# A change to a kernel

A Trainium2 kernel in Tile. Each change is traced through the code before it is run; then its result is given, and at the end why.

## The kernel

This version passes the check below. Parts that the changes do not touch are left out, as marked.

~~~python
from contextlib import ExitStack
import concourse.bass as bass
import concourse.tile as tile
from concourse import mybir
from concourse.bass import ts
from concourse.masks import make_identity
from concourse._compat import with_exitstack
F32 = mybir.dt.float32
AF = mybir.ActivationFunctionType
ALU = mybir.AluOpType
AX = mybir.AxisListType
P = 128
EPS = 1e-5
NEG = -1e30
@with_exitstack
def kernel_body(ctx: ExitStack, tc: tile.TileContext, a: dict, out: bass.AP):
    nc = tc.nc
    x = a["x"]
    B, T, D = x.shape
    NT = B * T
    KC = D // P
    SUP = 512
    NS = NT // SUP
    Q = SUP // P
    GRP = 2048
    NG = NT // GRP
    GB = GRP // T
    SG = GRP // SUP
    H1 = a["W1T"].shape[1]
    HC = H1 // P
    NL = a["WihT"].shape[0]
    G4 = a["WihT"].shape[2]
    NM = G4 // P
    assert T == 64 and D == 256 and NT % GRP == 0
    def rows(t):
        return t.rearrange("b t d -> (b t) d").rearrange("(s q p) d -> s p q d", p=P, q=Q)
    x_r, out_r = rows(x), rows(out)
    ctx.enter_context(tc.manual_schedule())
    const = ctx.enter_context(tc.tile_pool(name="const", bufs=1))
    psum = ctx.enter_context(tc.tile_pool(name="psum", bufs=8, space=bass.MemoryType.PSUM))
    lns = ctx.enter_context(tc.tile_pool(name="lns", bufs=3))
    dram = ctx.enter_context(tc.tile_pool(name="dram", bufs=1, space=bass.MemoryType.DRAM))
    hpool = ctx.enter_context(tc.tile_pool(name="hpool", bufs=1))
    lstm = ExitStack()
    lwb = lstm.enter_context(tc.tile_pool(name="lwb", bufs=1))
    def other_end(name, bufs):
        scope = ExitStack()
        return scope, scope.enter_context(tc.tile_pool(name=name, bufs=bufs, side="right"))
# ... lines 49 to 51 left out
    def bank():
        return psum.tile([P, 512], F32, tag="ps", name="ps")
    def load_const(name, src, shape, pool=const, queue=nc.sync):
        t = pool.tile(shape, F32, tag=name, name=name)
        queue.dma_start(t, src)
        return t
    def row_bcast(name, src, n, pool=const, queue=nc.sync):
        return load_const(name, bass.AP(tensor=src.tensor, offset=src.offset, ap=[[0, P], [1, n]]),
                          [P, n], pool, queue)
    def weight(name, src, pool=const, queue=nc.sync):
        k, m = src.shape
        return load_const(name, src.rearrange("(c p) m -> p c m", p=P), [P, k // P, m], pool, queue)
    ident = const.tile([P, P], F32, tag="ident", name="ident")
    make_identity(nc, ident)
    ones = first.tile([P, P], F32, tag="ones", name="ones")
    nc.gpsimd.memset(ones, 1.0)
    mhalf = const.tile([P, 8], F32, tag="mhalf", name="mhalf")
    nc.gpsimd.memset(mhalf, -0.5)
    def block_diag(name, src):
        t = first.tile([P, P], F32, tag=name, name=name)
        nc.vector.memset(t, 0.0)
        for r in range(0, P, T):
            nc.scalar.dma_start(t[r : r + T, r : r + T], src)
        return t
# ... lines 76 to 79 left out
    warm = const.tile([P, 1], F32, tag="warm", name="warm")
    nc.scalar.activation(warm, mhalf[:, 0:1], AF.Relu)
    con = {}
    def more_constants():
        con["wg1"] = weight("wg1", a["Wg1"], first)
        con["bg1"] = load_const("bg1", a["bg1"], [P, KC], first)
        con["bih"] = load_const("bih", a["bih"], [P, NL, NM])
        con["bhh"] = load_const("bhh", a["bhh"], [P, NL, NM])
        con["bn1"] = load_const("bn1", a["bn1"], [P, 3, HC])
        con["bn2"] = load_const("bn2", a["bn2"], [P, 3, KC])
        con["w1"] = weight("w1", a["W1T"])
    lbias = const.tile([P, NL, NM], F32, tag="lbias", name="lbias")
    rs_col = const.tile([P, 1], F32, tag="rs_col", name="rs_col")
    rsb = first.tile([P, D], F32, tag="rsb", name="rsb")
    rs_row = first.tile([P, P], F32, tag="rs_row", name="rs_row")
    ahT = const.tile([P, P], F32, tag="ahT", name="ahT")
    deg = const.tile([P, 4], F32, tag="deg", name="deg")
    adj3 = const.tile([P, 3, P], F32, tag="adj3", name="adj3")
    smask = const.tile([P, P], F32, tag="smask", name="smask")
    def row_sums():
        nc.vector.reduce_sum(rs_col, adj_bd, axis=AX.X)
        nc.vector.tensor_scalar_mul(rsb, bg0, rs_col)
        ps = bank()
        nc.tensor.matmul(ps[:, :P], ones, adjT_bd, start=True, stop=True)
        nc.vector.tensor_copy(rs_row, ps[:, :P])
    def adjacencies():
        nc.vector.tensor_add(lbias, con["bih"], con["bhh"])
        scr = first.tile([P, P], F32, tag="scr", name="scr")
# ... lines 108 to 116 left out
        dd = first.tile([P, P], F32, tag="dd", name="dd")
# ... lines 118 to 123 left out
        nc.gpsimd.affine_select(smask, adj_bd, pattern=[[-1, P]], base=0, channel_multiplier=1,
                                compare_op=ALU.is_ge, fill=NEG)
        nc.vector.memset(smask[T:P, 0:T], NEG)
        return dd
    def normalize(dd):
        ps = bank()
        nc.tensor.matmul(ps[:, :P], ones, dd, start=True, stop=True)
        nc.vector.scalar_tensor_tensor(ahT, ahT, deg[:, 3:4], ps[:, :P], op0=ALU.mult, op1=ALU.mult)
    def bcast_q(t):
        return t[:, None, :].to_broadcast([P, Q, t.shape[1]])
    def norm_of(pool, src):
        st = pool.tile([P, Q, 6], F32, tag="ln_st", name="ln_st")
        mv = pool.tile([P, Q, 2], F32, tag="ln_mv", name="ln_mv")
        rn = pool.tile([P, 2, Q], F32, tag="ln_rn", name="ln_rn")
        for q in range(Q):
            nc.vector.bn_stats(st[:, q, :], src[:, q, :])
            nc.vector.bn_aggr(mv[:, q, :], st[:, q, :])
        nc.vector.tensor_scalar_add(rn[:, 0, :], mv[:, :, 1], EPS)
        nc.gpsimd.tensor_tensor(rn[:, 0, :], rn[:, 0, :], mhalf[:, :Q], ALU.pow)
        nc.vector.scalar_tensor_tensor(rn[:, 1, :], mv[:, :, 0], -1.0, rn[:, 0, :],
                                       op0=ALU.mult, op1=ALU.mult)
        return rn
    def normalize_relu(h, src, rn):
        for q in range(Q):
            nc.scalar.activation(h[:, q, :], src[:, q, :], AF.Relu,
                                 bias=rn[:, 1, q : q + 1], scale=rn[:, 0, q : q + 1])
    def layernorm_relu(pool, src, tag="ln_h", bufs=None):
        rn = norm_of(pool, src)
        h = pool.tile([P, Q, D], F32, tag=tag, name=tag, bufs=bufs)
        normalize_relu(h, src, rn)
        return h
    def aggregate(pool, h, mT, tag, bufs=None):
        g = pool.tile([P, KC, SUP], F32, tag=tag, name=tag, bufs=bufs)
        for c in range(KC):
            p_ = bank()
            for q in range(Q):
                nc.tensor.matmul(p_[:, ts(q, P)], h[:, q, ts(c, P)], mT, start=True, stop=True)
            nc.vector.tensor_copy(g[:, c, :], p_)
        return g
    def to_token_major(src, add, dst):
        for q2 in range(0, Q, 2):
            p_ = bank().rearrange("p (q d) -> p q d", q=2)
            for q in range(2):
                for c in range(KC):
                    nc.tensor.transpose(p_[:, q, ts(c, P)], src(c, q2 + q), ident)
            nc.vector.tensor_add(dst[:, q2 : q2 + 2, :], add[:, q2 : q2 + 2, :], p_)
    hT = [(hpool if g < NG - 1 else hlast).tile([P, KC, GRP], F32, tag=f"hT{g}", name=f"hT{g}")
          for g in range(NG)]
    def place(s):
        return hbuf[s // SG], (s % SG) * SUP
    def graphs(s, c):
        v = hT[s // SG][:, c, :].rearrange("p (t b) -> p b t", b=GB)
        b = (s % SG) * (SUP // T)
        return v[:, b : b + SUP // T, :]
    def pipelined(gens, skew, live=()):
        gens, live, r = list(gens), list(live), 0
        while gens or live:
            if gens and r % skew == 0:
                live.insert(0, gens.pop(0))
            live = [g for g in live if next(g, "end") != "end"]
            r += 1
    A11, A12, A21, A22, S1, S2, S4 = range(7)
    S3 = A21
    OF = (None, A11, A12, S4, A22, S1, S2, S3)
    def load_lstm(src, tag, pool):
        w = pool.tile([P, 7, 4, P], F32, tag=tag, name=tag)
        v = src.rearrange("(c p) (g h m) -> h c p g m", p=P, g=4, m=P)
        for h in range(2):
            for c in range(2):
                nc.sync.dma_start(w[:, 2 * h + c], v[h, c])
        return w
    def weight_sums(w):
        g = nc.gpsimd
        g.tensor_add(w[:, S1], w[:, A21], w[:, A22])
        g.tensor_sub(w[:, S2], w[:, S1], w[:, A11])
        g.tensor_sub(w[:, S3], w[:, A11], w[:, A21])
        g.tensor_sub(w[:, S4], w[:, A12], w[:, S2])
    GATES = (("i", 0, AF.Sigmoid), ("g", 2, AF.Tanh), ("f", 1, AF.Sigmoid), ("o", 3, AF.Sigmoid))
    with tc.tile_pool(name="pa", bufs=2) as pa, tc.tile_pool(name="pax", bufs=3) as pax:
        def graph_part(s):
            xt = pax.tile([P, Q, D], F32, tag="xt", name="xt")
# ... lines 205 to 223 left out
            h1 = pa.tile([P, Q, D], F32, tag="h1", name="h1")
# ... lines 225 to 236 left out
            for o in range(KC):
# ... lines 238 to 241 left out
                t = pa.tile([P, SUP], F32, tag="h2", name="h2")
# ... lines 243 to 250 left out
    x1d = [dram.tile([P, Q, D], F32, tag=f"x1d{s}", name=f"x1d{s}") for s in range(NS)]
    pb, front, early = [], ExitStack(), [None] * 3
    def zslot(s, c):
        g, c0 = place(s)
        return g[:, c, c0 : c0 + SUP] if c < KC else zb[s][:, c - KC, :]
    def yslot(s, o):
        n, c = {(0, 0): (0, 0), (1, 1): (0, 1), (1, 0): (1, 1), (0, 1): (1, 0)}[s % 2, o]
        return zslot(s - s % 2 + n, c)
    def first_product(s):
        xt = pb[0].tile([P, Q, D], F32, tag="xt", name="xt")
# ... lines 261 to 263 left out
        hs = pb[0].tile([P, KC * SUP], F32, tag="hs", name="hs")
# ... lines 265 to 270 left out
        rn = norm_of(lns, xt)
# ... lines 272 to 276 left out
        ag = aggregate(pb[0], h, ahT, "ag", 2)
# ... lines 278 to 290 left out
    lg = lstm.enter_context(tc.tile_pool(name="lg", bufs=1))
    lh1 = lstm.enter_context(tc.tile_pool(name="lh1", bufs=1))
    even_state = ExitStack()
    lh0 = even_state.enter_context(tc.tile_pool(name="lh0", bufs=1))
    events = []
    def at(t, fn, *args):
        events.append((t, len(events), fn, args))
    def wide(v):
        return v.rearrange("p (w b) -> p w b", b=GB)
    def cols(blk, c, p, j):
        g, w0, n = blk
        v = hT[g][:, c, :].rearrange("p (t b) -> p t b", b=GB)
        return v[:, w0 * p + j : (w0 + n - 1) * p + j + 1 : p, :]
    def pairs_of(p):
        nw = T // p
        per = 512 // GB
        nblk = -(-nw // per)
        cut = [i * nw // nblk for i in range(nblk + 1)]
        parts = [(w0, w1 - w0) for w0, w1 in zip(cut, cut[1:])]
        if nblk % 2 == 0 and nw % nblk == 0:
            return [[(g, *w) for w in parts[k : k + 2]] for g in range(NG)
                    for k in range(0, nblk, 2)]
        return [[(g + d, *w) for d in range(2)] for g in range(0, NG, 2) for w in parts]
    def input_sums(st, j):
        b = [[cols(blk, c, st["p"], j) for c in range(KC)] for blk in st["blk"]]
        t = st["tx"] = []
        for k in range(4):
            t.append(wide(lg.tile([P, 512], F32, tag=f"tx{k}", name="tx")[:, : st["N"]]))
            yield nc.vector.tensor_sub(t[k], *((b[1][0], b[0][0]), (b[1][1], t[0]),
                                               (b[1][1], b[1][0]), (b[0][1], t[1 % len(t)]))[k])
    def state(st, n, h_of_o, last, j):
        o, tanh_c = (r["G"] for r in h_of_o)
        if last:
            for c in range(KC):
                nc.vector.tensor_mul(cols(st["blk"][n], c, st["p"], j),
                                     wide(o[:, n, c, : st["N"]]), wide(tanh_c[:, n, c, : st["N"]]))
            return
        if n == 0:
            st["h"] = st["pool"].tile([P, 2, KC, 512], F32, tag="h", name="h")
        nc.vector.tensor_mul(st["h"][:, n, :, : st["N"]], o[:, n, :, : st["N"]],
                             tanh_c[:, n, :, : st["N"]])
    def state_sums(st, engine):
        N = st["N"]
        t = st["th"] = st["pool"].tile([P, 3, 512], F32, tag="th", name="th")
        h = st["h"][:, :, :, :N]
        yield engine.tensor_sub(t[:, 0, :N], h[:, 1, 0], h[:, 0, 0])
        yield engine.tensor_sub(t[:, 1, :N], h[:, 1, 1], t[:, 0, :N])
        yield engine.tensor_sub(h[:, 1, 0], h[:, 1, 1], h[:, 1, 0])
        yield engine.tensor_sub(t[:, 2, :N], h[:, 0, 1], t[:, 1, :N])
    def gate(t0, st, j, l, w, gi, fn):
        N = st["N"]
# ... lines 342 to 358 left out
        def slot(n, hc):
            return r["G"][:, n, hc, :N]
        def new():
            r["G"] = lg.tile([P, 2, KC, 512], F32, tag="gate", name="gate", bufs=5)
        def act(n, hc, bank_=None):
            m = gi * KC + hc
            to = r["G"][:, :, hc, :N] if n is None else slot(n, hc)
            nc.scalar.activation(to, r[bank_][:, :N] if bank_ else to, fn,
                                 bias=lbias[:, l, m : m + 1])
        def add(n, hc, bank_):
            nc.vector.tensor_add(slot(n, hc), slot(n, hc), r[bank_][:, :N])
        def copy(op, n, hc, bank_):
            op(slot(n, hc), r[bank_][:, :N])
        at(t0 - 0.01, new)
# ... lines 373 to 382 left out
        at(t0 + 13.2, act, None, 0)
        at(t0 + 14.2, act, 0, 1, "a")
        return r, t0 + 15
    def both(fn, st, *tiles):
        def one(n):
            fn(*((t["G"] if isinstance(t, dict) and "G" in t else st["c"])[:, n, :, : st["N"]]
                 for t in tiles))
        return one
    def tanh_of(o_, c):
        nc.scalar.activation(o_, c, AF.Tanh)
    def step(t0, st, j, last, l, w, short_next):
        p = st["p"]
        u = 1 / 1.72 if j else 1 / 0.86
        sums = input_sums(st, j)
        for k in (-0.7, 0.1, 6.3, 7.1):
            at(t0 + k, next, sums)
        g, end, t = {}, {}, t0
        for name, gi, fn in GATES:
            if j or name != "f":
                g[name], end[name] = gate(t, st, j, l, w, gi, fn)
                t += 7
        if j == 0:
            def new_cell():
                st["c"] = st["pool"].tile([P, 2, KC, 512], F32, tag="cell", name="cell")
            e = end["g"]
            at(e - 0.01, new_cell)
            for n in range(2):
                at(e + 0.1 * n, both(nc.gpsimd.tensor_mul, st, "c", g["i"], g["g"]), n)
            squash, g["t"] = both(tanh_of, st, g["g"], "c"), g["g"]
            ready = e + 3.5 * u, e + 6.0 * u
            h_at = t + 13.3
        else:
            mul = both(nc.gpsimd.tensor_mul, st, g["g"], g["i"], g["g"])
            keep = both(nc.gpsimd.tensor_mul, st, "c", g["f"], "c")
            plus = both(nc.gpsimd.tensor_add, st, "c", "c", g["g"])
            keep_, plus_ = keep, plus
            e, when, h_at = end["f"], (0, 6 * u, 11 * u), t + 8.6
            if short_next:
                keep_ = both(nc.vector.tensor_mul, st, "c", g["f"], "c")
                plus_ = both(nc.vector.tensor_add, st, "c", "c", g["g"])
                when, h_at = (0.4, 11.0, 12.0), t + 14.3
            for n in range(2):
                at(end["g"] + 0.1 * n, mul, n)
                at(e + when[0] * n, (keep, keep_)[n], n)
                at(e + when[0] * n + 0.1, (plus, plus_)[n], n)
            squash, g["t"] = both(tanh_of, st, g["f"], "c"), g["f"]
            ready = e + when[1], e + when[2]
        for n in range(2):
            at(ready[n], squash, n)
            at(h_at + 0.8 * n, state, st, n, (g["o"], g["t"]), last, j)
        if not last:
            sums = state_sums(st, nc.vector if j else nc.gpsimd)
            for k in range(4):
                at(h_at + 1.6 + k * 0.8, next, sums)
        return t
    wt = {l: ([], []) for l in range(NL)}
    def load(l, which):
        src, tag = (a["WihT"], "wih") if which == 0 else (a["WhhT"], "whh")
        wt[l][which].append(load_lstm(src[l], tag, lwb if which or l % 2 else lwa))
    t = 0.0
    wt[0][0].append(wih0[0])
    for p in range(1, NL + 1):
        l = p - 1
        if p < NL:
            at(t + 7.5, load, l + 1, 0)
            at(t + (40 if p == 1 else 64), lambda l=l: weight_sums(wt[l + 1][0][0]))
        if p > 1:
            at(t + 7.5, load, l, 1)
        whh_due = p > 1
        pairs = pairs_of(p)
        for k in range(0, len(pairs), 2):
            sts = [{"blk": blk, "N": blk[0][2] * GB, "p": p, "pool": pool}
                   for blk, pool in zip(pairs[k : k + 2], (lh0, lh1))]
            for j in range(p):
                for st in sts:
                    if j and whh_due:
                        whh_due = False
                        at(t - 6, lambda l=l: weight_sums(wt[l][1][0]))
                    turn = j == p - 1 and 1 < p < NL and k + 2 >= len(pairs)
                    t = step(t, st, j, j == p - 1, l, wt[l], turn)
    t -= 28
    def make_room():
        even_state.close()
        odd_weights.close()
        pb.append(front.enter_context(tc.tile_pool(name="pb", bufs=3, side="right",
                                                   reuse_waits="tile")))
    def begin(s):
        early[s] = first_product(s)
        next(early[s])
    at(t + 8.4, make_room)
    for s, times in enumerate(((10.5, 12.5, 16.5, 28.3), (11.5, 22.3, 26.2, 31), (13, 33, 36.5))):
        at(t + times[0], begin, s)
        for when in times[1:]:
            at(t + when, lambda s: next(early[s]), s)
    for _, _, fn, args in sorted(events, key=lambda e: e[:2]):
        fn(*args)
    lstm.close()
    def bn_coeffs(pool, co, stats, c0, c1, prm, name):
        n = c1 - c0
        mv = pool.tile([P, n, 2], F32, tag=f"{name}mv{c0}", name=f"{name}mv")
        for c in range(n):
            nc.vector.bn_aggr(mv[:, c, :], stats[:, c0 + c, :, :].rearrange("p s k -> p (s k)"))
        scale, shift, v = (co[:, k, c0:c1] for k in range(3))
        nc.vector.tensor_scalar_add(v, mv[:, :, 1], EPS)
        nc.gpsimd.tensor_tensor(v, v, mhalf[:, :n], ALU.pow)
        nc.vector.tensor_mul(scale, v, prm[:, 1, c0:c1])
        nc.vector.tensor_mul(shift, mv[:, :, 0], scale)
        nc.vector.tensor_sub(shift, prm[:, 2, c0:c1], shift)
    co1 = const.tile([P, 3, HC], F32, tag="co1", name="co1")
    co2 = const.tile([P, 3, KC], F32, tag="co2", name="co2")
    spare = ctx.enter_context(tc.tile_pool(name="spare", bufs=1, reuse_waits="tile"))
    hbuf = [spare.tile([P, KC, GRP], F32, tag="hS", name="hS"), *hT]
    with tc.tile_pool(name="pz", bufs=1, reuse_waits="tile") as pz:
        w2 = pz.tile([P, 7, 2, P], F32, tag="w2", name="w2")
        for o in range(2):
            for c in range(2):
                nc.sync.dma_start(w2[:, 2 * o + c], a["W2T"].rearrange(
                    "(k c p) (o m) -> o c p k m", c=2, p=P, m=P)[o, c])
        zb = [pz.tile([P, HC - KC, SUP], F32, tag=f"z{s}", name=f"z{s}") for s in range(NS)]
        st1 = pz.tile([P, HC, NS, 6], F32, tag="st1", name="st1")
        st2 = pz.tile([P, KC, NS, 6], F32, tag="st2", name="st2")
        gens = [*early, *(first_product(s) for s in range(3, NS))]
        next(gens[3])
        next(gens[0])
        pipelined(gens[4:], 1, gens[3::-1])
        front.close()
        last.close()
        late = ctx.enter_context(tc.tile_pool(name="late", bufs=1, side="right", reuse_waits="tile"))
        wl2 = [weight(f"wl2_{k}", a["W"][k], late) for k in range(3)]
        bl2 = row_bcast("bl2", a["bias"], D, late)
        wqk = late.tile([P, KC, D], F32, tag="wqk", name="wqk")
        wvo = late.tile([P, KC, D], F32, tag="wvo", name="wvo")
        wqkv = weight("wqkv", a["Wqkv"], late)
        wo = weight("wo", a["Wo"], late)
        events = []
        def second_product(i, tp):
            t0 = 7.0 * i
            tt, banks = {}, {}
            def z(n, c):
                return zslot(2 * i + n, c)
            def relu(n, c):
                if i == 0 and n == 1 and c % 2 == 0:
                    nc.vector.tensor_scalar(z(n, c), z(n, c), co1[:, 0, c : c + 1],
                                            co1[:, 1, c : c + 1], op0=ALU.mult, op1=ALU.add)
                    nc.vector.tensor_scalar_max(z(n, c), z(n, c), 0.0)
                else:
                    nc.scalar.activation(z(n, c), z(n, c), AF.Relu, bias=co1[:, 1, c : c + 1],
                                         scale=co1[:, 0, c : c + 1])
            def sums(name, k, engine):
                if name != "T3" and name not in tt:
                    tt[name] = tp.tile([P, 2, SUP], F32, tag=name, name=name)
                b11, b21, b12, b22 = (z(n, 2 * k + c) for n in range(2) for c in range(2))
                if name == "T1":
                    engine.tensor_sub(tt["T1"][:, k], b12, b11)
                elif name == "T2":
                    engine.tensor_sub(tt["T2"][:, k], b22, tt["T1"][:, k])
                elif name == "T3":
                    engine.tensor_sub(b12, b22, b12)
                else:
                    engine.tensor_sub(tt["T4"][:, k], b21, tt["T2"][:, k])
            def product(name, j, ks=(0, 1)):
                new = name not in banks
                if new:
                    banks[name] = bank()
                for k in ks:
                    x_ = (z(0, 2 * k), z(0, 2 * k + 1), z(1, 2 * k + 1),
                          *(tt[v][:, k] if v in tt else None for v in ("T4", "T1", "T2")),
                          z(1, 2 * k))[j - 1]
                    nc.tensor.matmul(banks[name], w2[:, OF[j], k, :], x_, start=(new and k == 0),
                                     stop=(k == 1), skip_group_check=True)
            def evict(to, o, name):
                nc.scalar.activation(to, banks[name], AF.Identity, bias=con["bn2"][:, 0, o : o + 1])
            def add(to, src, name):
                nc.vector.tensor_add(to, src, banks[name])
            def y(n, o):
                return yslot(2 * i + n, o)
            def stats(n, o):
                nc.vector.bn_stats(st2[:, o, 2 * i + n, :], y(n, o))
            def at(t, fn, *args):
                events.append((t0 + t, len(events), fn, args))
            for k, (n, c) in enumerate(((0, 1), (0, 0), (0, 3), (0, 2), (1, 0), (1, 2), (1, 1), (1, 3))):
                at((-6.3, -5.8, -5.3, -4.4, -3.9, -3.4, -2.4, -1.9)[k], relu, n, c)
            for k, engine in enumerate((nc.vector, nc.gpsimd if i else nc.vector)):
                for name, t in (("T1", -2.8), ("T2", 0.1), ("T3", 0.6), ("T4", 1.6)):
                    at(t, sums, name, k, engine)
            for t, name, j in ((0, "c", 2), (1, "a", 1), (3, "b", 5), (5, "a", 6), (9, "a", 7),
                               (11, "b", 3), (13, "a", 4)):
                if i == 0 and t < 2:
                    at(t, product, name, j, (0,))
                    at(t + 1.1, product, name, j, (1,))
                else:
                    at(t, product, name, j)
            at(2.2, lambda: evict(y(0, 0), 0, "a"))
            at(3.1, lambda: add(y(0, 0), y(0, 0), "c"))
            at(3.6, stats, 0, 0)
            at(4, lambda: evict(y(1, 1), 1, "b"))
            at(6, lambda: evict(tt["T2"][:, 0], 0, "a"))
            at(10, lambda: add(y(1, 1), y(1, 1), "a"))
            at(10.5, stats, 1, 1)
            at(12, lambda: add(y(1, 0), tt["T2"][:, 0], "b"))
            at(12.5, stats, 1, 0)
            at(14.2, lambda: evict(y(0, 1), 1, "a"))
            at(15, stats, 0, 1)
        with tc.tile_pool(name="tp", bufs=2, reuse_waits="tile") as tp:
            for i in range(NS // 2):
                second_product(i, tp)
            for _, _, fn, args in sorted(events, key=lambda e: e[:2]):
                fn(*args)
        bn_coeffs(lns, co2, st2, 0, KC, con["bn2"], "bn2")
        wT = late.tile([P, 3 * KC, D], F32, tag="wT", name="wT")
        for k in range(3):
            p_ = bank().rearrange("p (d c) -> p d c", d=KC)
            for d in range(KC):
                for c in range(KC):
                    nc.tensor.transpose(p_[:, d, ts(c, P)], wqkv[:, c, ts(k * KC + d, P)], ident)
            nc.scalar.copy(wT[:, k * KC : (k + 1) * KC, :], p_)
        def weight_product(left, right, to):
            p_ = bank().rearrange("p (c m) -> p c m", c=KC)
            for c in range(KC):
                for d in range(KC):
                    nc.tensor.matmul(p_[:, c, :], wT[:, left * KC + d, ts(c, P)], right[:, d, :],
                                     start=(d == 0), stop=(d == KC - 1))
            nc.scalar.copy(to, p_)
        weight_product(0, wT[:, KC : 2 * KC, :], wqk)
    with tc.tile_pool(name="pc", bufs=2, reuse_waits="tile") as pc, \
            tc.tile_pool(name="pc1", bufs=1, reuse_waits="tile") as pc1:
        def rest(s):
            x1 = pc.tile([P, Q, D], F32, tag="x1", name="x1")
            nc.sync.dma_start(x1, x1d[s])
            y = [yslot(s, c) for c in range(KC)]
            for c in range(KC):
                nc.vector.tensor_scalar(y[c], y[c], co2[:, 0, c : c + 1], co2[:, 1, c : c + 1],
                                        op0=ALU.mult, op1=ALU.add)
            yield
            x2 = pc.tile([P, Q, D], F32, tag="x2", name="x2")
            to_token_major(lambda c, q: y[c][:, ts(q, P)], x1, x2)
            if s == 0:
                weight_product(2, wo, wvo)
            h = layernorm_relu(pc, x2)
            nc.gpsimd.tensor_add(x2, x2, bcast_q(bl2))
            yield
            ag = pc1.tile([P, KC, 3, SUP], F32, tag="ag3", name="ag3")
            for c in range(KC):
                for q2 in range(0, Q, 2):
                    half = [bank()[:, : 6 * T].rearrange("p (q k n) -> p q k n", q=2, k=3)
                            for _ in range(2)]
                    for q in range(2):
                        for b in range(2):
                            r = slice(b * T, (b + 1) * T)
                            nc.tensor.matmul(half[b][:, q], h[r, q2 + q, ts(c, P)], adj3[r, :, r],
                                             start=True, stop=True)
                    for b in range(2):
                        copy = nc.vector.tensor_copy if b else nc.scalar.copy
                        to = ag[:, c, :, q2 * P : (q2 + 2) * P].rearrange("p k (q n) -> p q k n", q=2)
                        copy(to[:, :, :, b * T : (b + 1) * T], half[b])
            yield
            x3 = pc.tile([P, Q, D], F32, tag="x3", name="x3", bufs=4)
            for q2 in range(0, Q, 2):
                p_ = bank().rearrange("p (q d) -> p q d", q=2)
                for q in range(2):
                    for n in range(3 * KC):
                        c, k = divmod(n, 3)
                        nc.tensor.matmul(p_[:, q, :], ag[:, c, k, ts(q2 + q, P)], wl2[k][:, c, :],
                                         start=(n == 0), stop=(n == 3 * KC - 1))
                nc.vector.tensor_add(x3[:, q2 : q2 + 2, :], x2[:, q2 : q2 + 2, :], p_)
            h = layernorm_relu(pc, x3, "ln_h3")
            yield
            h3T = pc.tile([P, KC, SUP], F32, tag="h3T", name="h3T")
            for c in range(KC):
                p_ = bank()
                for q in range(Q):
                    nc.tensor.transpose(p_[:, ts(q, P)], h[:, q, ts(c, P)], ident)
                nc.vector.tensor_copy(h3T[:, c, :], p_)
            yield
            qk = pc1.tile([P, KC, SUP], F32, tag="qk", name="qk")
            for o in range(KC):
                p_ = bank()
                for c in range(KC):
                    nc.tensor.matmul(p_, wqk[:, c, ts(o, P)], h3T[:, c, :],
                                     start=(c == 0), stop=(c == KC - 1))
                nc.scalar.copy(qk[:, o, :], p_)
            hw = pc.tile([P, Q, D], F32, tag="hw", name="hw")
            for q2 in range(0, Q, 2):
                p_ = bank().rearrange("p (q d) -> p q d", q=2)
                for q in range(2):
                    for c in range(KC):
                        nc.tensor.matmul(p_[:, q, :], h3T[:, c, ts(q2 + q, P)], wvo[:, c, :],
                                         start=(c == 0), stop=(c == KC - 1))
                nc.scalar.copy(hw[:, q2 : q2 + 2, :], p_)
            yield
            p_ = bank()
            for q in range(Q):
                for c in range(KC):
                    nc.tensor.matmul(p_[:, ts(q, P)], qk[:, c, ts(q, P)], h3T[:, c, ts(q, P)],
                                     start=(c == 0), stop=(c == KC - 1))
            sc = pc1.tile([P, Q, P], F32, tag="sc", name="sc")
            nc.vector.scalar_tensor_tensor(sc, p_.rearrange("p (q n) -> p q n", q=Q), D ** -0.5,
                                           bcast_q(smask), op0=ALU.mult, op1=ALU.add)
            mx = pc.tile([P, 3, Q], F32, tag="mx", name="mx", bufs=3)
            nc.vector.tensor_reduce(mx[:, 0, :], sc, AX.X, ALU.max, negate=True)
            for q in range(Q):
                nc.scalar.activation(sc[:, q, :], sc[:, q, :], AF.Exp, bias=mx[:, 0, q : q + 1],
                                     accum_out=mx[:, 1, q : q + 1])
            yield
            p_ = bank()
            for q in range(Q):
                nc.tensor.transpose(p_[:, ts(q, P)], sc[:, q, :], ident)
            eT = pc1.tile([P, SUP], F32, tag="eT", name="eT")
            nc.vector.tensor_copy(eT, p_)
            nc.vector.reciprocal(mx[:, 2, :], mx[:, 1, :])
            yield
            for q2 in range(0, Q, 2):
                p_ = bank().rearrange("p (q d) -> p q d", q=2)
                for q in range(2):
                    nc.tensor.matmul(p_[:, q, :], eT[:, ts(q2 + q, P)], hw[:, q2 + q, :],
                                     start=True, stop=True)
                for q in range(2):
                    nc.vector.scalar_tensor_tensor(x3[:, q2 + q, :], p_[:, q, :],
                                                   mx[:, 2, q2 + q : q2 + q + 1],
                                                   x3[:, q2 + q, :], op0=ALU.mult, op1=ALU.add)
            nc.sync.dma_start(out_r[s], x3)
            yield
        pipelined(map(rest, range(NS)), 2)
def kernel(x, adj, L0_gnn_Wg0, L0_gnn_bg0, L0_gnn_Wg1, L0_gnn_bg1, L0_gnn_Wih, L0_gnn_Whh,
           L0_gnn_bih, L0_gnn_bhh, L1_gnn_W1, L1_gnn_b1, L1_gnn_g1, L1_gnn_be1, L1_gnn_W2,
           L1_gnn_b2, L1_gnn_g2, L1_gnn_be2, L2_gnn_W, L2_gnn_bias, L3_gnn_Wqkv, L3_gnn_Wo):
    import numpy as np
    import concourse.bacc as bacc
    from concourse.bass_utils import run_bass_kernel_spmd as run
    def cols(v):
        v = np.asarray(v)
        v = v.reshape(*v.shape[:-1], -1, P)
        return np.moveaxis(v, -1, 0)
    laid = {
        "x": x, "adj": adj, "adjT": np.asarray(adj).T,
        "Wg0": L0_gnn_Wg0, "bg0": L0_gnn_bg0, "Wg1": L0_gnn_Wg1, "bg1": cols(L0_gnn_bg1),
        "WihT": np.asarray(L0_gnn_Wih).transpose(0, 2, 1),
        "WhhT": np.asarray(L0_gnn_Whh).transpose(0, 2, 1),
        "bih": cols(L0_gnn_bih), "bhh": cols(L0_gnn_bhh),
        "W1T": np.asarray(L1_gnn_W1).T, "W2T": np.asarray(L1_gnn_W2).T,
        "bn1": cols(np.stack([L1_gnn_b1, L1_gnn_g1, L1_gnn_be1])),
        "bn2": cols(np.stack([L1_gnn_b2, L1_gnn_g2, L1_gnn_be2])),
        "W": L2_gnn_W, "bias": L2_gnn_bias, "Wqkv": L3_gnn_Wqkv, "Wo": L3_gnn_Wo,
    }
    nc = bacc.Bacc("TRN2", target_bir_lowering=False, num_devices=1)
    arrays, aps = {}, {}
    for name, v in laid.items():
        v = np.ascontiguousarray(v)
        arrays[f"in_{name}_dram"] = v
        aps[name] = nc.dram_tensor(f"in_{name}_dram", v.shape, mybir.dt.from_np(v.dtype),
                                   kind="ExternalInput").ap()
    out = nc.dram_tensor("out_dram", x.shape, F32, kind="ExternalOutput").ap()
    with tile.TileContext(nc) as tc:
        kernel_body(tc, aps, out)
    r = run(nc, [arrays], core_ids=[0])
    return r.results[0]["out_dram"]
~~~

## The check

Each version is built for the chip and then run in the instruction-level simulator with its race detector on. The run must end, and the outputs must be finite and agree with the reference within bounds. A version can fail by a data race, a semaphore race, a deadlock, NaN or inf, wrong values, a read of memory that it has not written, or a refusal by the build. The simulator fills memory that was never written with NaN and refuses most reads of bytes that still belong to an earlier tile. Tile gives a tile its slot at its first write; tiles of one tag take their slots in the order in which the code first writes them, while other ready work may be reordered; a deadlock over slots is found when the kernel is built.

## Change 1, to the kernel above

~~~diff
--- before.py
+++ after.py
@@ -511,6 +511,7 @@
         wl2 = [weight(f"wl2_{k}", a["W"][k], late) for k in range(3)]
         bl2 = row_bcast("bl2", a["bias"], D, late)
         wqk = late.tile([P, KC, D], F32, tag="wqk", name="wqk")
+        aqk = late.tile([P, 7, P], F32, tag="aqk", name="aqk")
         wvo = late.tile([P, KC, D], F32, tag="wvo", name="wvo")
         wqkv = weight("wqkv", a["Wqkv"], late)
         wo = weight("wo", a["Wo"], late)
@@ -604,105 +605,251 @@
                                      start=(d == 0), stop=(d == KC - 1))
             nc.scalar.copy(to, p_)
         weight_product(0, wT[:, KC : 2 * KC, :], wqk)
+        for o in range(2):
+            for c in range(2):
+                nc.gpsimd.tensor_copy(aqk[:, 2 * o + c, :], wqk[:, c, ts(o, P)])
+        weight_sums(aqk)
+    PERIOD, HALF = 52.5, SUP // 2
+    NP = NS // 2
     with tc.tile_pool(name="pc", bufs=2, reuse_waits="tile") as pc, \
             tc.tile_pool(name="pc1", bufs=1, reuse_waits="tile") as pc1:
-        def rest(s):
-            x1 = pc.tile([P, Q, D], F32, tag="x1", name="x1")
-            nc.sync.dma_start(x1, x1d[s])
+        events = []
+        def rest(s, at, only_pair, t_T, t_G, t_W, t_h, t_QH, t_S, t_soft, t_E, t_O, end):
+            first_, v = s == 0, {}
             y = [yslot(s, c) for c in range(KC)]
-            for c in range(KC):
+            def two(p_):
+                return p_.rearrange("p (q d) -> p q d", q=2)
+            def q2s(k):
+                return slice(2 * k, 2 * k + 2)
+            def load():
+                v["x1"] = pc.tile([P, Q, D], F32, tag="x1", name="x1")
+                nc.sync.dma_start(v["x1"], x1d[s])
+            def affine(c):
                 nc.vector.tensor_scalar(y[c], y[c], co2[:, 0, c : c + 1], co2[:, 1, c : c + 1],
                                         op0=ALU.mult, op1=ALU.add)
-            yield
-            x2 = pc.tile([P, Q, D], F32, tag="x2", name="x2")
-            to_token_major(lambda c, q: y[c][:, ts(q, P)], x1, x2)
-            if s == 0:
-                weight_product(2, wo, wvo)
-            h = layernorm_relu(pc, x2)
-            nc.gpsimd.tensor_add(x2, x2, bcast_q(bl2))
-            yield
-            ag = pc1.tile([P, KC, 3, SUP], F32, tag="ag3", name="ag3")
-            for c in range(KC):
-                for q2 in range(0, Q, 2):
-                    half = [bank()[:, : 6 * T].rearrange("p (q k n) -> p q k n", q=2, k=3)
-                            for _ in range(2)]
-                    for q in range(2):
-                        for b in range(2):
-                            r = slice(b * T, (b + 1) * T)
-                            nc.tensor.matmul(half[b][:, q], h[r, q2 + q, ts(c, P)], adj3[r, :, r],
-                                             start=True, stop=True)
+            def turn(k):
+                if k == 0:
+                    v["x2"] = pc.tile([P, Q, D], F32, tag="x2", name="x2")
+                v["T"] = two(bank())
+                for q in range(2):
+                    for c in range(KC):
+                        nc.tensor.transpose(v["T"][:, q, ts(c, P)], y[c][:, ts(2 * k + q, P)], ident)
+            def turned(k):
+                nc.vector.tensor_add(v["x2"][:, q2s(k)], v["x1"][:, q2s(k)], v["T"])
+            def norm(src, tag, halves, t_rows, t_relu):
+                def new():
+                    v["st"] = pc.tile([P, Q, 6], F32, tag="ln_st", name="ln_st", bufs=4)
+                    v["mv"] = pc.tile([P, Q, 2], F32, tag="ln_mv", name="ln_mv", bufs=4)
+                    v["rn"] = pc.tile([P, 2, Q], F32, tag="ln_rn", name="ln_rn", bufs=4)
+                    v[tag] = pc.tile([P, Q, D], F32, tag=tag, name=tag)
+                def stats(q):
+                    nc.vector.bn_stats(v["st"][:, q, :], v[src][:, q, :])
+                    nc.vector.bn_aggr(v["mv"][:, q, :], v["st"][:, q, :])
+                def root(qs):
+                    rn = v["rn"][:, 0, qs]
+                    nc.vector.tensor_scalar_add(rn, v["mv"][:, qs, 1], EPS)
+                    nc.gpsimd.tensor_tensor(rn, rn, mhalf[:, : qs.stop - qs.start], ALU.pow)
+                def shift(qs):
+                    nc.vector.scalar_tensor_tensor(v["rn"][:, 1, qs], v["mv"][:, qs, 0], -1.0,
+                                                   v["rn"][:, 0, qs], op0=ALU.mult, op1=ALU.mult)
+                def relu(q):
+                    nc.scalar.activation(v[tag][:, q, :], v[src][:, q, :], AF.Relu,
+                                         bias=v["rn"][:, 1, q : q + 1], scale=v["rn"][:, 0, q : q + 1])
+                at(t_rows[0] - 0.01, new)
+                for q in range(Q):
+                    at(t_rows[q // 2] + 0.6 * (q % 2), stats, q)
+                for k, qs in enumerate((q2s(0), q2s(1)) if halves else (slice(0, Q),)):
+                    at(t_relu[k] - 1.5, root, qs)
+                    at(t_relu[k] - 0.1, shift, qs)
+                    for q in range(qs.start, qs.stop):
+                        at(t_relu[k] + 0.6 * (q - qs.start), relu, q)
+            def biased():
+                nc.gpsimd.tensor_add(v["x2"], v["x2"], bcast_q(bl2))
+            def graphs3(c, k):
+                if "ag" not in v:
+                    v["ag"] = pc.tile([P, KC, 3, SUP], F32, tag="ag3", name="ag3")
+                half = [bank()[:, : 6 * T].rearrange("p (q k n) -> p q k n", q=2, k=3)
+                        for _ in range(2)]
+                for q in range(2):
                     for b in range(2):
-                        copy = nc.vector.tensor_copy if b else nc.scalar.copy
-                        to = ag[:, c, :, q2 * P : (q2 + 2) * P].rearrange("p k (q n) -> p q k n", q=2)
-                        copy(to[:, :, :, b * T : (b + 1) * T], half[b])
-            yield
-            x3 = pc.tile([P, Q, D], F32, tag="x3", name="x3", bufs=4)
-            for q2 in range(0, Q, 2):
-                p_ = bank().rearrange("p (q d) -> p q d", q=2)
+                        r = slice(b * T, (b + 1) * T)
+                        nc.tensor.matmul(half[b][:, q], v["h2"][r, 2 * k + q, ts(c, P)], adj3[r, :, r],
+                                         start=True, stop=True)
+                for b in range(2):
+                    copy = nc.vector.tensor_copy if b else nc.scalar.copy
+                    to = v["ag"][:, c, :, 2 * k * P : (2 * k + 2) * P]
+                    copy(to.rearrange("p k (q n) -> p q k n", q=2)[:, :, :, b * T : (b + 1) * T], half[b])
+            def weigh(k):
+                p_ = v["W"] = two(bank())
                 for q in range(2):
                     for n in range(3 * KC):
-                        c, k = divmod(n, 3)
-                        nc.tensor.matmul(p_[:, q, :], ag[:, c, k, ts(q2 + q, P)], wl2[k][:, c, :],
-                                         start=(n == 0), stop=(n == 3 * KC - 1))
-                nc.vector.tensor_add(x3[:, q2 : q2 + 2, :], x2[:, q2 : q2 + 2, :], p_)
-            h = layernorm_relu(pc, x3, "ln_h3")
-            yield
-            h3T = pc.tile([P, KC, SUP], F32, tag="h3T", name="h3T")
-            for c in range(KC):
+                        c, m = divmod(n, 3)
+                        nc.tensor.matmul(p_[:, q, :], v["ag"][:, c, m, ts(2 * k + q, P)],
+                                         wl2[m][:, c, :], start=(n == 0), stop=(n == 3 * KC - 1))
+            def weighed(k):
+                if k == 0:
+                    v["x3"] = pc.tile([P, Q, D], F32, tag="x3", name="x3", bufs=4)
+                nc.vector.tensor_add(v["x3"][:, q2s(k)], v["x2"][:, q2s(k)], v["W"])
+            def h3(c):
+                if c == 0:
+                    v["h3T"] = pc.tile([P, KC, SUP], F32, tag="h3T", name="h3T")
                 p_ = bank()
                 for q in range(Q):
-                    nc.tensor.transpose(p_[:, ts(q, P)], h[:, q, ts(c, P)], ident)
-                nc.vector.tensor_copy(h3T[:, c, :], p_)
-            yield
-            qk = pc1.tile([P, KC, SUP], F32, tag="qk", name="qk")
-            for o in range(KC):
+                    nc.tensor.transpose(p_[:, ts(q, P)], v["h3"][:, q, ts(c, P)], ident)
+                v["h", c] = p_
+            def h3_copy(c):
+                nc.vector.tensor_copy(v["h3T"][:, c, :], v["h", c])
+            def b_(c, n):
+                return v["h3T"][:, c, ts(n, HALF)]
+            def qsum(k):
+                if k == 1:
+                    v["t"] = pc1.tile([P, 5, HALF], F32, tag="tq", name="tq")
+                t = v["t"]
+                nc.vector.tensor_sub(t[:, k], *(None, (b_(0, 1), b_(0, 0)), (b_(1, 1), t[:, 1]),
+                                                (b_(1, 1), b_(0, 1)), (b_(1, 0), t[:, 2]))[k])
+            def c_(o, n):
+                return v["qk"][:, o, ts(n, HALF)]
+            def qproduct(name, j):
+                new = ("q", name) not in v
+                if new:
+                    v["q", name] = bank()[:, :HALF]
+                if "qk" not in v:
+                    v["qk"] = pc1.tile([P, KC, SUP], F32, tag="qk", name="qk")
+                x_ = (b_(0, 0), b_(1, 0), b_(1, 1), *(v["t"][:, k] for k in (4, 1, 2, 3)))[j - 1]
+                nc.tensor.matmul(v["q", name], aqk[:, OF[j], :], x_, start=new,
+                                 stop=(name, j) in (("a", 4), ("b", 3), ("c", 2)), skip_group_check=True)
+            def qcopy(o, n, name):
+                nc.scalar.copy(c_(o, n), v["q", name])
+            def qadd(o, n, name):
+                nc.vector.tensor_add(c_(o, n), c_(o, n), v["q", name])
+            def qdirect(o):
+                if o == 0:
+                    v["qk"] = pc1.tile([P, KC, SUP], F32, tag="qk", name="qk")
                 p_ = bank()
                 for c in range(KC):
-                    nc.tensor.matmul(p_, wqk[:, c, ts(o, P)], h3T[:, c, :],
+                    nc.tensor.matmul(p_, wqk[:, c, ts(o, P)], v["h3T"][:, c, :],
                                      start=(c == 0), stop=(c == KC - 1))
-                nc.scalar.copy(qk[:, o, :], p_)
-            hw = pc.tile([P, Q, D], F32, tag="hw", name="hw")
-            for q2 in range(0, Q, 2):
-                p_ = bank().rearrange("p (q d) -> p q d", q=2)
+                nc.scalar.copy(v["qk"][:, o, :], p_)
+            def hv(q):
+                if q == 0:
+                    v["hw"] = pc.tile([P, Q, D], F32, tag="hw", name="hw")
+                if q % 2 == 0:
+                    v["H"] = two(bank())
+                for c in range(KC):
+                    nc.tensor.matmul(v["H"][:, q % 2, :], v["h3T"][:, c, ts(q, P)], wvo[:, c, :],
+                                     start=(c == 0), stop=(c == KC - 1))
+            def hv_copy(k):
+                nc.scalar.copy(v["hw"][:, q2s(k)], v["H"])
+            def scores():
+                v["S"] = bank()
+                for q in range(Q):
+                    for c in range(KC):
+                        nc.tensor.matmul(v["S"][:, ts(q, P)], v["qk"][:, c, ts(q, P)],
+                                         v["h3T"][:, c, ts(q, P)], start=(c == 0), stop=(c == KC - 1))
+            def masked():
+                v["sc"] = pc1.tile([P, Q, P], F32, tag="sc", name="sc")
+                nc.vector.scalar_tensor_tensor(v["sc"], v["S"].rearrange("p (q n) -> p q n", q=Q),
+                                               D ** -0.5, bcast_q(smask), op0=ALU.mult, op1=ALU.add)
+            def largest():
+                v["mx"] = pc.tile([P, 3, Q], F32, tag="mx", name="mx")
+                nc.vector.tensor_reduce(v["mx"][:, 0, :], v["sc"], AX.X, ALU.max, negate=True)
+            def exps(q):
+                nc.scalar.activation(v["sc"][:, q, :], v["sc"][:, q, :], AF.Exp,
+                                     bias=v["mx"][:, 0, q : q + 1], accum_out=v["mx"][:, 1, q : q + 1])
+            def turn_e(qs):
+                if qs.start == 0:
+                    v["eT"] = pc1.tile([P, SUP], F32, tag="eT", name="eT")
+                v["E"] = bank()
+                for q in range(qs.start, qs.stop):
+                    nc.tensor.transpose(v["E"][:, ts(q, P)], v["sc"][:, q, :], ident)
+            def turned_e(qs):
+                c = slice(qs.start * P, qs.stop * P)
+                nc.vector.tensor_copy(v["eT"][:, c], v["E"][:, c])
+                nc.vector.reciprocal(v["mx"][:, 2, qs], v["mx"][:, 1, qs])
+            def attend(k):
+                v["O", k] = two(bank())
                 for q in range(2):
-                    for c in range(KC):
-                        nc.tensor.matmul(p_[:, q, :], h3T[:, c, ts(q2 + q, P)], wvo[:, c, :],
-                                         start=(c == 0), stop=(c == KC - 1))
-                nc.scalar.copy(hw[:, q2 : q2 + 2, :], p_)
-            yield
-            p_ = bank()
+                    nc.tensor.matmul(v["O", k][:, q, :], v["eT"][:, ts(2 * k + q, P)],
+                                     v["hw"][:, 2 * k + q, :], start=True, stop=True)
+            def attended(k):
+                for q in range(2 * k, 2 * k + 2):
+                    nc.vector.scalar_tensor_tensor(v["x3"][:, q, :], v["O", k][:, q % 2, :],
+                                                   v["mx"][:, 2, q : q + 1], v["x3"][:, q, :],
+                                                   op0=ALU.mult, op1=ALU.add)
+                if end:
+                    nc.sync.dma_start(out_r[s, :, q2s(k)], v["x3"][:, q2s(k)])
+                elif k:
+                    nc.sync.dma_start(out_r[s], v["x3"])
+            at(t_T - 8, load)
+            for c in range(KC):
+                at(t_T - 2 + 0.6 * c, affine, c)
+            for k in range(2):
+                at(t_T + 0.45 * k, turn, k)
+                at(t_T + 0.45 * k + 0.01, turned, k)
+            if first_:
+                norm("x2", "h2", True, (t_T + 0.455, t_T + 1.8), (t_T + 3.2, t_T + 4.6))
+                at(t_T + 7, biased)
+            else:
+                norm("x2", "h2", False, (t_T + 1.5, t_T + 2.8), (t_T + 6,))
+                at(t_T + 9, biased)
+            for k in range(4):
+                at(t_G + 0.8 * k, graphs3, *((k % 2, k // 2) if first_ else (k // 2, k % 2)))
+            for k in range(2):
+                at(t_W[k], weigh, k)
+                at(t_W[k] + 5.3, weighed, k)
+            norm("x3", "h3", False, (t_W[0] + 5.8, t_W[1] + 5.8), (t_W[1] + 8.8,))
+            for c in range(KC):
+                at(t_h + 0.45 * c, h3, c)
+                at(t_h + 0.45 * (c + 1), h3_copy, c)
+            if not end:
+                for k in range(1, 5):
+                    at(t_h + 1.1 + 0.35 * k, qsum, k)
+                u = 0.43
+                for k, (name, j) in ((0, ("c", 2)), (1, ("a", 1)), (4, ("b", 5)), (5, ("a", 6)),
+                                     (8, ("b", 3)), (9, ("a", 7)), (13, ("a", 4))):
+                    at(t_QH + k * u, qproduct, name, j)
+                for q, k in enumerate((2, 6, 10, 14)):
+                    at(t_QH + k * u, hv, q)
+                at(t_QH + 2 * u, qcopy, 0, 0, "a")
+                at(t_QH + 3 * u, qadd, 0, 0, "c")
+                at(t_QH + 5.1 * u, qcopy, 1, 1, "b")
+                at(t_QH + 6.1 * u, qcopy, 0, 1, "a")
+                at(t_QH + 8 * u, hv_copy, 0)
+                at(t_QH + 10.1 * u, qadd, 1, 1, "a")
+                at(t_QH + 10.2 * u, qadd, 0, 1, "b")
+                at(t_QH + 14.1 * u, qcopy, 1, 0, "a")
+                at(t_QH + 16 * u, hv_copy, 1)
+            else:
+                for o in range(KC):
+                    at(t_QH[0] + 1.7 * o, qdirect, o)
+                for q in range(Q):
+                    at(t_QH[1 + q], hv, q)
+                for k in range(2):
+                    at(t_QH[2 + 2 * k] + 0.75, hv_copy, k)
+            at(t_S, scores)
+            at(t_S + 2, masked)
+            at(t_soft, largest)
             for q in range(Q):
-                for c in range(KC):
-                    nc.tensor.matmul(p_[:, ts(q, P)], qk[:, c, ts(q, P)], h3T[:, c, ts(q, P)],
-                                     start=(c == 0), stop=(c == KC - 1))
-            sc = pc1.tile([P, Q, P], F32, tag="sc", name="sc")
-            nc.vector.scalar_tensor_tensor(sc, p_.rearrange("p (q n) -> p q n", q=Q), D ** -0.5,
-                                           bcast_q(smask), op0=ALU.mult, op1=ALU.add)
-            mx = pc.tile([P, 3, Q], F32, tag="mx", name="mx", bufs=3)
-            nc.vector.tensor_reduce(mx[:, 0, :], sc, AX.X, ALU.max, negate=True)
-            for q in range(Q):
-                nc.scalar.activation(sc[:, q, :], sc[:, q, :], AF.Exp, bias=mx[:, 0, q : q + 1],
-                                     accum_out=mx[:, 1, q : q + 1])
-            yield
-            p_ = bank()
-            for q in range(Q):
-                nc.tensor.transpose(p_[:, ts(q, P)], sc[:, q, :], ident)
-            eT = pc1.tile([P, SUP], F32, tag="eT", name="eT")
-            nc.vector.tensor_copy(eT, p_)
-            nc.vector.reciprocal(mx[:, 2, :], mx[:, 1, :])
-            yield
-            for q2 in range(0, Q, 2):
-                p_ = bank().rearrange("p (q d) -> p q d", q=2)
-                for q in range(2):
-                    nc.tensor.matmul(p_[:, q, :], eT[:, ts(q2 + q, P)], hw[:, q2 + q, :],
-                                     start=True, stop=True)
-                for q in range(2):
-                    nc.vector.scalar_tensor_tensor(x3[:, q2 + q, :], p_[:, q, :],
-                                                   mx[:, 2, q2 + q : q2 + q + 1],
-                                                   x3[:, q2 + q, :], op0=ALU.mult, op1=ALU.add)
-            nc.sync.dma_start(out_r[s], x3)
-            yield
-        pipelined(map(rest, range(NS)), 2)
+                at(t_soft + 0.7 + 0.6 * q, exps, q)
+            for k, qs in enumerate((q2s(0), q2s(1)) if end else (slice(0, Q),)):
+                at(t_E + 0.2 * k, turn_e, qs)
+                at(t_E + 0.2 * k + 0.1, turned_e, qs)
+            for k in range(2):
+                at(t_O + 0.86 * k, attend, k)
+                at(t_O + 0.86 * k + 0.9, attended, k)
+        for i in range(NP):
+            t0, first_, end = PERIOD * i, i == 0, i == NP - 1
+            def at(t, fn, *args, t0=t0):
+                events.append((t0 + t, len(events), fn, args))
+            rest(2 * i, at, i, -8.6 if first_ else -27.8, 0, (7.0, 12.6), 25.6, 32.6, 40.0, 42.7,
+                 49.6 if end else 46.5, 51.5 if end else 48.85, False)
+            if first_:
+                at(-7.6, weight_product, 2, wo, wvo)
+            rest(2 * i + 1, at, i, -3.0 if first_ else -20.6, 12.3 if first_ else 3.5, (19.5, 26.5), 39.1,
+                 (42.0, 45.4, 48.3, 49.1, 50.3) if end else 42.0, 46.3 if end else 50.6,
+                 49.0 if end else 59.5, 53.4 if end else 64.7, 54.4 if end else 70.3, end)
+        for _, _, fn, args in sorted(events, key=lambda e: e[:2]):
+            fn(*args)
 def kernel(x, adj, L0_gnn_Wg0, L0_gnn_bg0, L0_gnn_Wg1, L0_gnn_bg1, L0_gnn_Wih, L0_gnn_Whh,
            L0_gnn_bih, L0_gnn_bhh, L1_gnn_W1, L1_gnn_b1, L1_gnn_g1, L1_gnn_be1, L1_gnn_W2,
            L1_gnn_b2, L1_gnn_g2, L1_gnn_be2, L2_gnn_W, L2_gnn_bias, L3_gnn_Wqkv, L3_gnn_Wo):
~~~

### Trace

1. The hunks, in order.
- Hunk 1: new tile `aqk` [128, 7, 128] fp32 in `late`, 3584 bytes per partition.
- Hunk 2a: four GpSimd copies `wqk` → `aqk[:, 0..3]`, then `weight_sums(aqk)`.
- Hunk 2b: `rest` becomes timed events, pairs (A = 2i, B = 2i+1) at `PERIOD` 52.5.
- Tags: `ag3` moves to `pc` (2 slots); new `tq` in `pc1`; `ln_st`, `ln_mv`, `ln_rn` get 4 slots; `mx` 3 → 2; `ln_h`, `ln_h3` become `h2`, `h3`.
- `qk` becomes a seven-product form in banks "a", "b", "c"; the last B uses `qdirect` and split stores.

2. `aqk`. Slot `2*o + c` holds `wqk[:, c, ts(o, P)]`, the lhsT of the old loop, so A11, A12, A21, A22 = 0..3. All operands are SBUF, legal for GpSimd. `weight_sums` writes S1 and S2, then S3 over A21 after S1 has read it, then S4. All seven slots are written before the first `qproduct`.

3. Algebra, with b_cn = `b_(c, n)`. t1 = b01−b00, t2 = b11−t1, t3 = b11−b01, t4 = b10−t2; `t[:, 0]` is never read. Products: P1 = A11·b00, P2 = A12·b10, P3 = S4·b11, P4 = A22·t4, P5 = S1·t1, P6 = S2·t2, P7 = S3·t3. In units of u:
- c(0,0): copy of a = P1 at 2, plus c = P2 at 3.
- c(1,1): copy of b = P5 at 5.1, plus a = P1+P6+P7 at 10.1 (P7 at 9).
- c(0,1): copy of a = P1+P6 at 6.1, plus b = P5+P3 at 10.2 (P3 at 8).
- c(1,0): a = P1+P6+P7+P4 at 14.1.
Expanding c(0,1): S1·t1 + S2·(b11−t1) = A11·t1 + S2·b11; adding A11·b00 and (A12−S2)·b11 gives A11·b01 + A12·b11. The blocks are right.

4. PSUM flags. `start=new` fires once per named bank, and each name has its own `bank()`. The Trainium skill, PSUM — Partial Sum Buffer, states that a synchronised read in mid-group is allowed and that the last flag has no effect. In `hv` the second `start` in bank H clears bits only after group q = 0 has finished. The row tiles in `graphs3` keep separate banks `half[0]`, `half[1]`.

5. Write before read through the dict `v`, times relative to t0.
- s = 0, t_T = −8.6: `turned` −8.59, −8.14; stats −8.145, −7.545, −6.8, −6.2; root −6.9, −5.5; relu −5.4..−3.4; `biased` −1.6; `graphs3` from 0.
- Other s: stats +1.5..+3.4, root +4.5, shift +5.9, relu +6..+7.8, `biased` +9. s = 1 ends relu at 4.8, `graphs3` begins 12.3.
- `v["W"]`: weigh 7.0, weighed 12.3, weigh 12.6, weighed 17.9, stats of rows 2, 3 at 18.4, 19.0. B: 19.5, 24.8, 26.5, 31.8, stats 32.3.
- `h3` relu ends 23.2 (A), 37.1 (B); transposes at 25.6, 39.1.
- `qsum` ends 28.1 < 32.6 and 41.6 < 42.0.
- `v["H"]`: copy at 8u precedes the new bank at 10u; last B: copy 49.05 precedes 49.1.
- `wvo` is written at −7.6, first read at 33.46.
- The second `new` (12.79) replaces `st`, `mv`, `rn` after the first norm's last use.
Every read finds its writer earlier in the sorted list.

6. Two-slot tags. `x2`: A(i) last read 17.9, B(i) 31.8; A(i+1) first write 24.71, B(i+1) 31.91, so two live at most, by a margin of 0.11. `h3T`: A 26.05–40, B 39.55–50.6. `hw`: A 36.04–49.71, B 45.44–71.16, next A 88.5. `mx`: A 42.7–50.61, B 59.5–72.06. `ag3`: A to 12.6, B to 26.5, next 52.5. `x1` and `h2` have wide gaps.

7. One-slot tags. `tq`: A last read 38.19, B first write 40.55. `qk`: A read 40.0, B written 42.86 (last pair 42.0). `eT`: A read to 49.71, B written 64.8; last pair A read to 52.36, B written 53.5. `sc` in middle pairs: A 42.0–46.5, B 52.6–64.7.

8. `sc` in the last pair. B's `masked` is at 46.3 + 2 = 48.3, but A's `turn_e`, the last reader of A's `sc`, is at 49.6. B's first write comes before the only slot is free. Is that a cycle? `masked` on VectorE waits for A's four transposes on TensorE. Those need:
- A's `exps` on ScalarE at 43.4–45.2, fed by `largest` at 42.7, all earlier than 48.3;
- TensorE's earlier work `hv(1)` 48.3 and `hv(2)` 49.1, which read `h3T` (copied by 40.0) and `wvo`;
- banks for H and E. Held then: S of B (behind `masked`) and the first H (freed by ScalarE's `hv_copy` at 49.05, ahead of B's `exps` at 49.7). Eight allocations back from E is the `h3` bank of 39.1, read at 39.55.
`turn_e` only names `eT`; its first write is `turned_e` on VectorE at 49.7. No path leads from the transposes back to VectorE work after 48.3. With engine queues in program order this is a stall. What `tc.manual_schedule()` does with a release that lies later in the trace, the Trainium skill does not say.

9. Bank pressure elsewhere. Longest holds: W from 12.6 to 17.9 in pair 0, with six `graphs3` banks taken at 13.1–14.7, each copied out at once, seven in all. Bank a from 33.03 to 38.66 sees H, b, H: with c, five of eight.

10. SBUF. B is not printed. B = 256 gives 128 KiB of `hbuf` plus 128 KiB of `zb`, which could not have passed, so B = 128 (NS = 16, NG = 4) is the largest case. Bytes: `pc` 90112 + 768 = 90880; `pc1` 5120 + 4096 + 2048 + 2048 = 13312; `late` 29184 (with `Wo` taken as 256 × 256); `hpool` and `spare` 65536; sum 198912. Printed `const` tiles about 7500 + 96·NL, `lns` about 600. Total near 207400 against about 208 KiB, about 5.3 KiB free. Lines 49–51 and 76–79 are left out and are not counted. The `pz` phase grows by 3584 to roughly 199 KiB.

11. Removed blocks and stores. The old code had no manual waits; the `yield`s only ordered the trace. `affine` runs once per (s, c) on disjoint `yslot` views in `hbuf`, which outlives `pz`. Stores: `out_r[s]` after `attended(1)`; the last B stores `q2s(0)` and `q2s(1)`, covering all four rows. The last A is called with `end` False and stores whole.

12. Weighing. Values, write order, banks and space close. The riskiest new access is B's `masked` write of `sc` in the last pair, with a slot deadlock at build as the failure if the trace order were held across all engines. It is closed by `nc.tensor.transpose(v["E"][:, ts(q, P)], v["sc"][:, q, :], ident)`, which depends on nothing queued behind `masked`. The thin SBUF margin ranks second. The forecast is a pass, with moderate confidence.

Verdict before the run: it passes the check (chance of passing: 56 in 100).

### Result

The version passed the check.

## Why change 1 passed

A near version deadlocked:

~~~text
DeadlockException: Deadlock detected!
Tile x2_7097 (needed by I-7103, InstTensorTensor from kernel.py::638) is waiting for a slot of tag 'x2' (without tag= or offset=, a tile's tag is its name) of pool 'pc' (bufs=2); all of that tag's slots are held by x2_6857, x2_7028.
If the tiles on a line above must be live at the same time, raise bufs= for their tag or give some of them another tag.
  line 882, in kernel: with tile.TileContext(nc) as tc:
~~~

From that version to this one (the hunks that bear on the fault; 5 others are left out):

~~~diff
--- before.py
+++ after.py
@@ -846,5 +846,5 @@
             if first_:
                 at(-7.6, weight_product, 2, wo, wvo)
-            rest(2 * i + 1, at, i, -3.0 if first_ else -20.8, 12.3 if first_ else 3.5, (19.5, 26.5), 39.1,
+            rest(2 * i + 1, at, i, -3.0 if first_ else -20.6, 12.3 if first_ else 3.5, (19.5, 26.5), 39.1,
                  (42.0, 45.4, 48.3, 49.1, 50.3) if end else 42.0, 46.3 if end else 50.6,
                  49.0 if end else 59.5, 53.4 if end else 64.7, 54.4 if end else 70.3, end)
~~~

The place that the message names is tag `x2` in `pc`, which has two slots. Times are relative to pair i's `t0`. B(i)'s `x2` is last read by `weighed(1)` at 26.5 + 5.3 = 31.8. A(i+1)'s `x2` is first written at 52.5 − 27.8 + 0.01 = 24.71 and is held until 70.4. B(i+1)'s first write, `turned(0)`, must therefore follow 31.8. The argument `-3.0 if first_ else -20.6` puts it at 31.91.

The near version has `-20.8`, which gives 31.71. A third `x2` then asks for a slot while two are held, as the message says: `x2_7097` waits on `x2_6857` and `x2_7028`. `I-7103` is likely `turned(0)`, and the holders are likely B(i) and A(i+1).

The rule has two parts. From the message: a first write waits for a free slot of its tag. From the code: `turned` and `weighed` are both `nc.vector.tensor_add`, so the read that frees the slot is queued behind the waiting write. The Trainium skill, PSUM — Partial Sum Buffer, states that VectorE's queue is strict FIFO. That `tc.manual_schedule()` keeps the sorted order is inferred from the deadlock.

In the original kernel, `pipelined(map(rest, range(NS)), 2)` ended the reads of `x2` for s two rounds before s+2 wrote. The `-20.6` edit alone on the near version: not run.

On a chip. No chip run of this version is shown, and a pass in the simulator leaves that open.

The trace in hindsight. The forecast was right. Step 6 decided it: 31.91 against 31.8, margin 0.11, both correct. It did not note that both accesses are on VectorE, and step 12 ranked `sc` and space as the risks while leaving out `x2`.

One figure in step 10 is false: "B = 256 gives 128 KiB of `hbuf`". `hbuf` is `hS` plus eight `hT` tiles, 9 × 16384 bytes = 144 KiB; the conclusion stands.

Step 10 rested on a guessed B and on left-out lines. Step 8 left `tc.manual_schedule()` open. The pass settles both for the build and the simulator: the space fits, and `masked` at 48.3 waiting for `turn_e` at 49.6 forms no cycle.

To carry over. When a stage is rewritten as timed events under `tc.manual_schedule()`, list each tag's first write and last read across neighbouring pairs and compare the live count with `bufs`. Where a write needs a slot that a later event frees, check whether that event sits on the same engine or depends on work queued behind the write.
